# A change to a kernel

A Trainium2 kernel in Tile for eight cores. Each change is traced through the code before it is run; then its result is given, and at the end why.

## The inputs

From the reference program:

~~~python
kernel_name = 'mk_decoder_preln_d1_seqx_r4_ea51df'
~~~

The reference program's inputs, by name, type and shape, before any split over the cores:

~~~text
x: bfloat16 [4, 1024, 256]
ctx_1024: bfloat16 [4, 64, 256]
L0_attn_W_qkv: bfloat16 [256, 768]
L0_attn_b_qkv: bfloat16 [768]
L0_attn_W_out: bfloat16 [256, 256]
L0_attn_b_out: bfloat16 [256]
L0_xattn_Wq: bfloat16 [256, 256]
L0_xattn_bq: bfloat16 [256]
L0_xattn_Wk: bfloat16 [256, 256]
L0_xattn_bk: bfloat16 [256]
L0_xattn_Wv: bfloat16 [256, 256]
L0_xattn_bv: bfloat16 [256]
L0_xattn_Wo: bfloat16 [256, 256]
L0_xattn_bo: bfloat16 [256]
L0_ffn_W_fc: bfloat16 [1024, 256]
L0_ffn_ln_w: bfloat16 [1024]
L0_ffn_ln_b: bfloat16 [1024]
L0_ffn_W_proj: bfloat16 [256, 1024]
~~~

## The kernel

This version passes the check below.

~~~python
import numpy as np
import concourse.bass as bass
from concourse import mybir
F32 = mybir.dt.float32
BF16 = mybir.dt.bfloat16
ACTF = mybir.ActivationFunctionType
ALU = mybir.AluOpType
AXX = mybir.AxisListType.X
P = 128
E = 256
H = 16
D = 16
HID = 1024
LN_EPS = 1e-5
ALL8 = ("core_a", "core_b", "hbm")
def input_shard_spec():
    return {
        "x": (("core_a", "core_b"), "hbm", None),
        "ctx_1024": (("core_a", "core_b"), None, None),
        "L0_ffn_W_fc": (ALL8, None),
        "L0_ffn_W_proj": (None, ALL8),
        "L0_ffn_ln_w": (ALL8,),
        "L0_ffn_ln_b": (ALL8,),
    }
def peer(arm, src_rank, dst_rank):
    from concourse.libnrt import PhysicalAddress, get_dma_mask_from_physical, logical_to_physical_core_id
    base = arm.logical - arm.logical % 8
    src = logical_to_physical_core_id(base + src_rank, arm.node_id_4)
    dst = logical_to_physical_core_id(base + dst_rank, arm.node_id_4)
    pa = PhysicalAddress.from_phys(dst, node_id=arm.node_id_4)
    return pa.pnc, pa.rid, get_dma_mask_from_physical(src, dst)
def kernel(tc, ins, outs):
    from contextlib import ExitStack
    with ExitStack() as st:
        build(tc, ins, outs[0], st)
def build(tc, ins, out, st):
    nc = tc.nc
    V, A, T, G = nc.vector, nc.scalar, nc.tensor, nc.gpsimd
    cpool = st.enter_context(tc.tile_pool(name="const", bufs=1))
    wpool = st.enter_context(tc.tile_pool(name="work", bufs=2))
    ppool = st.enter_context(tc.tile_pool(name="probs", bufs=8))
    psS = st.enter_context(tc.tile_pool(name="psS", bufs=2, space=bass.MemoryType.PSUM))
    psO = st.enter_context(tc.tile_pool(name="psO", bufs=1, space=bass.MemoryType.PSUM))
    psM = st.enter_context(tc.tile_pool(name="psM", bufs=2, space=bass.MemoryType.PSUM))
    def misc(shape, dt=F32):
        return psM.tile(shape, dt, name="misc")
    def bigp(shape):
        return psS.tile(shape, F32, name="S")
    def const(shape, dt, name):
        return cpool.tile(shape, dt, name=name)
    A.preload_act_table_set("natural_log_exp_and_others")
    xv = ins["x"][0].rearrange("(p t) d -> p t d", t=4)
    xt = [const([P, n, E], BF16, f"xt{i}") for i, n in enumerate((1, 1, 2))]
    xs = [xt[0][:, 0, :], xt[1][:, 0, :], xt[2][:, 0, :], xt[2][:, 1, :]]
    hm = np.zeros((P, 140), np.float32)
    hm[:, :128] = np.eye(P)
    for p in range(P):
        hm[p, 128 + p // 16] = 1.0
        hm[p, 136 + p // 16 % 4] = 1.0
    import ml_dtypes
    cst_d = nc.inline_tensor(hm.astype(ml_dtypes.bfloat16), name="cst_d")
    cst = const([P, 140], BF16, "cst")
    ident = cst[:, 0:128]
    wq = ins["L0_attn_W_qkv"][:, :].rearrange("(k p) n -> p k n", p=P)
    wqkv = [const([P, 2, E], BF16, f"wqkv{i}") for i in range(3)]
    borow = const([1, E], BF16, "borow")
    nc.sync.dma_start(out=xt[0][:], in_=xv[:, 0:1, :])
    A.dma_start(out=wqkv[0][:], in_=wq[:, :, 0:256])
    nc.sync.dma_start(out=cst[:], in_=cst_d[:, :])
    bqc = const([P, 2], BF16, "bqc")
    A.dma_start(out=bqc[:], in_=ins["L0_attn_b_qkv"][0:256].rearrange("(c p) -> p c", p=P))
    nc.sync.dma_start(out=xt[1][:], in_=xv[:, 1:2, :])
    A.dma_start(out=wqkv[1][:], in_=wq[:, :, 256:512])
    nc.sync.dma_start(out=xt[2][:], in_=xv[:, 2:4, :])
    nc.sync.dma_start(out=wqkv[2][:], in_=wq[:, :, 512:768])
    epsc = const([P, 1], F32, "epsc")
    V.memset(epsc[:], LN_EPS)
    mhalf = const([P, 2], F32, "mhalf")
    ones_b = const([P, P], BF16, "ones_b")
    V.memset(ones_b[:], 1.0)
    ones_f = const([P, P], F32, "ones_f")
    scr = const([P, 512], BF16, "scr")
    V.memset(scr[:], 0.0)
    b2row = const([P, E], BF16, "b2row")
    bqf = const([P, 2], F32, "bqf")
    KV = [const([P, 2, 528], BF16, f"KV{g}") for g in range(4)]
    def Kap(t, c):
        return KV[t // 2][:, t % 2, c * P:(c + 1) * P]
    def Vap(t):
        return KV[t // 2][:, t % 2, 256:528].rearrange("p (h e) -> p h e", e=17)
    mask4 = const([P, 4, P], BF16, "mask4")
    mask8 = const([P, 8, P], BF16, "mask8")
    xnT = [const([P, 2, P], BF16, f"xnT{u}") for u in range(4)]
    Qm = [const([P, 2, 4, P], BF16, f"Qm{u}") for u in range(4)]
    QT = [const([P, 2, P], BF16, f"QT{u}") for u in range(4)]
    def rstd_pool(var, n, rs=None, eps=True):
        if rs is None:
            rs = wpool.tile([P, n], F32, name="ln_rs")
        if eps:
            ve = wpool.tile([P, n], F32, name="ln_ve")
            V.tensor_scalar(ve[:], var, LN_EPS, None, ALU.add)
            var = ve[:]
        G.tensor_tensor(rs[:], var, mhalf[:, :n], ALU.pow)
        return rs
    def stats(t, mv):
        bs = wpool.tile([P, 6], F32, name="u_bs")
        V.bn_stats(bs[:], xs[t])
        V.bn_aggr(mv, bs[:])
    def rstd_act(mv, n):
        lg = wpool.tile([P, n], F32, name="u_lg")
        A.activation(lg[:], mv, ACTF.Ln, bias=epsc[:])
        rs = wpool.tile([P, n], F32, name="u_rs")
        A.activation(rs[:], lg[:], ACTF.Exp, scale=-0.5)
        return rs
    def unit_norm(t, mean, rs):
        xn = wpool.tile([P, E], BF16, name="u_xn")
        V.tensor_scalar(xn[:], xs[t], mean, rs, ALU.subtract, ALU.mult)
        return xn
    def unit_T(t, xn):
        tp = misc([P, 2, P], BF16)
        for k in range(2):
            T.transpose(tp[:, k, :], xn[:, k * P:(k + 1) * P], ident)
        V.tensor_copy(xnT[t][:], tp[:])
    def unit_q(t, q):
        for c in range(2):
            for k in range(2):
                T.matmul(q[:, c * P:(c + 1) * P], lhsT=wqkv[0][:, k, c * P:(c + 1) * P], rhs=xnT[t][:, k, :],
                         start=(k == 0), stop=(k == 1))
    def unit_k(t, kk):
        for c in range(2):
            for k in range(2):
                T.matmul(kk[:, c * P:(c + 1) * P], lhsT=wqkv[1][:, k, c * P:(c + 1) * P], rhs=xnT[t][:, k, :],
                         start=(k == 0), stop=(k == 1))
    def unit_v(t):
        v = misc([P, E])
        for k in range(2):
            T.matmul(v[:], lhsT=xnT[t][:, k, :], rhs=wqkv[2][:, k, :], start=(k == 0), stop=(k == 1))
        V.tensor_copy(Vap(t)[:, :, 0:16], v[:].rearrange("p (h d) -> p h d", d=16))
    def qmask(u, c):
        V.tensor_tensor(Qm[u][:, c], QT[u][:, c, :].unsqueeze(1).to_broadcast([P, 4, P]), mask4[:], ALU.mult)
    def load_w(name):
        t = const([P, 2, E], BF16, "w_" + name)
        nc.sync.dma_start(out=t[:], in_=ins[name][:, :].rearrange("(k p) n -> p k n", p=P))
        return t
    fcs = const([P, E], BF16, "fcs")
    nc.sync.dma_start(out=fcs[:], in_=ins["L0_ffn_W_fc"][:, :])
    pjs = const([P, 2, P], BF16, "pjs")
    nc.sync.dma_start(out=pjs[:], in_=ins["L0_ffn_W_proj"][:, :].rearrange("(k p) h -> p k h", p=P))
    wout = load_w("L0_attn_W_out")
    ctxt = const([64, E], BF16, "ctxt")
    nc.sync.dma_start(out=ctxt[:], in_=ins["ctx_1024"][0])
    wk2 = load_w("L0_xattn_Wk")
    wq2 = load_w("L0_xattn_Wq")
    wv2 = load_w("L0_xattn_Wv")
    wo2 = load_w("L0_xattn_Wo")
    cols = const([P, 6], BF16, "cols")
    lnwb = const([P, 2], BF16, "lnwb")
    G.dma_start(out=cols[:, 0:2], in_=ins["L0_attn_b_qkv"][512:768].rearrange("(c p) -> p c", p=P))
    boutb = const([P, E], BF16, "boutb")
    G.dma_start(out=boutb[:], in_=ins["L0_attn_b_out"][:].unsqueeze(0).to_broadcast([P, E]))
    G.dma_start(out=lnwb[:, 0:1], in_=ins["L0_ffn_ln_w"][:].unsqueeze(1))
    G.dma_start(out=lnwb[:, 1:2], in_=ins["L0_ffn_ln_b"][:].unsqueeze(1))
    def late_loads():
        G.dma_start(out=cols[:, 2:4], in_=ins["L0_xattn_bv"][:].rearrange("(c p) -> p c", p=P))
        G.dma_start(out=cols[:, 4:6], in_=ins["L0_xattn_bq"][:].rearrange("(c p) -> p c", p=P))
        G.dma_start(out=borow[:], in_=ins["L0_xattn_bo"][:].unsqueeze(0))
    W = {}
    def transpose_w(src, name):
        dst = const([P, 2, E], BF16, name)
        tp = misc([P, 2, E], BF16)
        for o in range(2):
            for k in range(2):
                T.transpose(tp[:, k, o * P:(o + 1) * P], src[:, o, k * P:(k + 1) * P], ident)
        V.tensor_copy(dst[:], tp[:])
        return dst
    def prep_x():
        lr = const([P, 2, P], BF16, "lr")
        sc = const([P, 2], F32, "bsc")
        V.tensor_scalar(sc[:], cols[:, 0:2], 1.0 / 16.0, None, ALU.mult)
        for k in range(2):
            V.tensor_scalar(lr[:, k, :], ones_b[:], sc[:, k:k + 1], None, ALU.mult)
        yield 0, .5, 2
        bp = misc([P, E])
        for k in range(2):
            T.matmul(bp[:], lhsT=lr[:, k, :], rhs=wout[:, k, :], start=(k == 0), stop=(k == 1))
        b1 = const([P, E], F32, "b1")
        V.tensor_tensor(b1[:], bp[:], boutb[:], ALU.add)
        W["b1"] = b1
        yield .26, .33, 1
        ctxT = const([P, 2, 2, 64], BF16, "ctxT")
        ctp = misc([P, 2, 64], BF16)
        for k in range(2):
            T.transpose(ctp[:, k, :], ctxt[:, k * P:(k + 1) * P], cst[0:64, 0:64])
        V.tensor_copy(ctxT[:], ctp[:].unsqueeze(2).to_broadcast([P, 2, 2, 64]))
        yield .25, .2, 1
        wkT = transpose_w(wk2, "wkT")
        yield .26, .33, 1
        K2m = const([P, 2, 8, 64], BF16, "K2m")
        k2 = misc([P, 2, 64])
        for c in range(2):
            for k in range(2):
                T.matmul(k2[:, c, :], lhsT=wkT[:, k, c * P:(c + 1) * P], rhs=ctxT[:, k, 0, :],
                         start=(k == 0), stop=(k == 1))
        k2s = const([P, 2, 64], BF16, "k2s")
        V.tensor_copy(k2s[:], k2[:])
        yield .16, .15, 1
        for c in range(2):
            V.tensor_tensor(K2m[:, c], k2s[:, c, :].unsqueeze(1).to_broadcast([P, 8, 64]),
                            mask8[:, :, 0:64], ALU.mult)
            yield 0, .34, 1
        W["wqT"] = transpose_w(wq2, "wqT")
        W["bq2"] = const([P, 2], F32, "bq2f")
        V.tensor_copy(W["bq2"][:], cols[:, 4:6])
        W["K2m"] = K2m
        yield .26, .4, 1
        wvT = transpose_w(wv2, "wvT")
        yield .26, .33, 1
        v2 = misc([P, E])
        for k in range(2):
            T.matmul(v2[:], lhsT=ctxT[:, k, :, :], rhs=wvT[:, k, :], start=(k == 0), stop=(k == 1))
        v2v = v2[:].rearrange("p (pr two d) -> p pr two d", two=2, d=16)
        for i in range(2):
            hs = slice(64 * i, 64 * i + 64)
            V.tensor_copy(V2x[hs, :, i, 0:16], v2v[hs, :, i, :])
        W["V2ok"] = 1
        yield .26, .4, 1
        W["woT"] = transpose_w(wo2, "woT")
        yield .26, .33, 1
        bp = misc([1, E])
        for k in range(2):
            T.matmul(bp[:], lhsT=cols[:, 2 + k:3 + k], rhs=W["woT"][:, k, :], start=(k == 0), stop=(k == 1))
        V.tensor_tensor(b2row[0:1, :], bp[:], borow[:], ALU.add)
        W["b2"] = b2row
        yield .35, .33, 1
    V2x = const([P, 8, 2, 17], BF16, "V2x")
    xb = const([P, 4, E], BF16, "xb")
    asum = const([P, 2], F32, "asum")
    gall = const([P, 8, 2], F32, "gall")
    wsh = const([P, 770], BF16, "wsh")
    wts = const([P, 8, 770], BF16, "wts")
    lnwf = const([P, 2], F32, "lnwf")
    def prep_pool():
        G.memset(V2x[:], 0.0)
        for i in range(2):
            G.memset(V2x[64 * i:64 * i + 64, :, i, 16:17], 1.0)
        G.memset(wsh[:, 512:513], 1.0)
        G.memset(wsh[:, 513:514], -1.0)
        G.tensor_copy(lnwf[:], lnwb[:])
        yield 0, 0, 1
        while "b1" not in W:
            yield 0, 0, 1
        for t in range(4):
            G.tensor_tensor(xb[:, t, :], xs[t], W["b1"][:], ALU.add)
            yield 0, 0, 1
        W["xb"] = 1
    def prep_f(cc):
        V.tensor_reduce(asum[:, 0:1], fcs[:], AXX, ALU.add, apply_absolute_value=True)
        V.tensor_reduce(asum[:, 1:2], pjs[:].rearrange("p a b -> p (a b)"), AXX, ALU.add, apply_absolute_value=True)
        cc.remote_dma_broadcast_einops(gall[:].rearrange("p r w -> p r w"), asum[:], remote_sem=cc.sems[2],
                                       repeat="R p f -> S p R f")
        cc.wait_inc(cc.sems[2], 16, acquire=[gall[:]])
        yield 0, .7, 14
        gsum = const([P, 2], F32, "gsum")
        V.tensor_reduce(gsum[:], gall[:].rearrange("p r w -> p w r"), AXX, ALU.add)
        yield 0, .1, 1
        gm = misc([P, 2])
        T.matmul(gm[:], lhsT=ones_f[:], rhs=gsum[:], start=True, stop=True)
        thr = const([P, 2, 2], F32, "thr")
        V.tensor_scalar(thr[:, :, 0], gm[:], 1.0 / (HID * E), 1e-6, ALU.mult, ALU.add)
        V.tensor_scalar(thr[:, :, 1], thr[:, :, 0], -0.5, None, ALU.mult)
        V.tensor_scalar(thr[:, :, 0], thr[:, :, 0], 0.5, None, ALU.mult)
        yield .1, .4, 1
        tern = []
        for wi, w in enumerate((fcs[:], pjs[:].rearrange("p a b -> p (a b)"))):
            ta = const([P, E], BF16, f"ta{wi}")
            tb = const([P, E], BF16, f"tb{wi}")
            V.tensor_scalar(ta[:], w, thr[:, wi, 1:2], 1.0, ALU.is_ge, ALU.subtract)
            V.tensor_scalar(tb[:], w, thr[:, wi, 0:1], None, ALU.is_gt)
            V.tensor_tensor(tb[:], tb[:], ta[:], ALU.add)
            tern.append(tb)
            yield 0, .6, 2
        tp = misc([P, 2, 2, P], BF16)
        for wi in range(2):
            for k in range(2):
                T.transpose(tp[:, wi, k, :], tern[wi][:, k * P:(k + 1) * P], ident)
        V.tensor_copy(wsh[:, 0:256], tp[:, 0])
        wp0 = const([P, E], BF16, "wp0")
        V.tensor_copy(wp0[:], tp[:, 1])
        yield .26, .4, 1
        G.tensor_scalar(wsh[:, 256:512], wp0[:], lnwf[:, 0:1], None, ALU.mult)
        G.tensor_scalar(wsh[:, 514:770], wp0[:], lnwf[:, 1:2], None, ALU.mult)
        cc.remote_dma_broadcast_einops(wts[:], wsh[:], remote_sem=cc.sems[3], repeat="R p f -> S p R f")
        cc.wait_inc(cc.sems[3], 16, acquire=[wts[:]])
        yield 0, 0, 9
        wsum = const([P, 4, 512], F32, "wsum")
        for t in range(4):
            for k, o in ((0, 256), (1, 514)):
                G.tensor_tensor(wsum[:, t, k * E:(k + 1) * E], wts[:, 2 * t, o:o + 256], wts[:, 2 * t + 1, o:o + 256],
                                ALU.add)
                yield 0, 0, 1
        for a, c in ((0, 1), (2, 3), (0, 2)):
            for k in range(2):
                ks = slice(k * E, (k + 1) * E)
                G.tensor_tensor(wsum[:, a, ks], wsum[:, a, ks], wsum[:, c, ks], ALU.add)
                yield 0, 0, 1
        W["wsum"] = wsum
        yield 0, 0, 1
        for k in range(2):
            col_sum(k)
            yield .5, .35, 2
        for b in range(2):
            add_c0(b)
            yield 0, 0, 1
    def col_sum(k):
        for nm in ("c0", "cs")[k:k + 1]:
            cs = misc([P, E])
            T.matmul(cs[:], lhsT=ones_f[:], rhs=W["wsum"][:, 0, (1 - k) * E:(2 - k) * E], start=True, stop=True)
            W[nm] = const([P, E], F32, nm + "f")
            V.tensor_copy(W[nm][:], cs[:])
    rall = const([P, 8, H], F32, "rall")
    cnt = const([P, 2], F32, "cnt")
    def normalise(O, idx=None):
        Ov = O[:, 0:272].rearrange("p (h e) -> p h e", e=17)
        if idx is None:
            r = wpool.tile([P, H], F32, name="rl")[:]
        else:
            r = rall[:, idx, :]
        V.reciprocal(r, Ov[:, :, 16])
        ao = wpool.tile([P, E], BF16, name="ao")
        V.tensor_tensor(ao[:].rearrange("p (h d) -> p h d", d=16), Ov[:, :, 0:16],
                        r.unsqueeze(2).to_broadcast([P, H, D]), ALU.mult)
        return ao
    def o_sum(b):
        o = wpool.tile([P, 272], F32, name="osum")
        V.tensor_copy(o[:], Ob[b][1][:, 0:272])
        yield
        V.tensor_tensor(o[:], o[:], Ob[b][0][:, 0:272], ALU.add)
        yield o
    def count_safe(j, idxs):
        n = len(idxs) * H
        r = rall[:, idxs[0]:idxs[-1] + 1, :].rearrange("p a h -> p (a h)")
        ok = wpool.tile([P, n], F32, name=f"ok{j}")
        V.tensor_scalar(ok[:], r, 1e-22, None, ALU.is_ge)
        ok2 = wpool.tile([P, n], F32, name=f"okb{j}")
        V.scalar_tensor_tensor(ok2[:], r, 1e22, ok[:], ALU.is_le, ALU.mult, accum_out=cnt[:, j:j + 1])
    def safe_flag(tile):
        cm = tile[:, 130:131]
        for j in range(2):
            T.matmul(cm, lhsT=ones_f[:], rhs=cnt[:, j:j + 1], start=(j == 0), stop=(j == 1),
                     skip_group_check=True)
        V.tensor_scalar(flag[:], cm[0:1, :], P * 8 * H - 0.5, None, ALU.is_gt)
    flag = const([1, 1], mybir.dt.int32, "flag")
    def safe_transpose(p):
        tp = misc([P, 8, P], BF16)
        for i in range(8):
            T.transpose(tp[:, i, :], p[:, i * P:(i + 1) * P], ident)
        pT = wpool.tile([P, 8, P], BF16, name="pT")
        V.tensor_copy(pT[:], tp[:])
        return pT
    def recompute():
        ds = bass.ds
        qall = const([P, 8, P], BF16, "qall")
        qw = const([P, 16, P], BF16, "qw")
        osb = const([P, 16, 17], F32, "osb")
        xall = const([P, 4, E], F32, "xall")
        gall2 = const([P, 4, 8 * P], BF16, "gall2")
        xcall = const([P, 4, E], F32, "xcall")
        yall = const([P, 4, E], BF16, "yall")
        for u in range(4):
            V.tensor_copy(qall[:, 2 * u:2 * u + 2, :], QT[u][:])
        with tc.For_i(0, 4) as b:
            for c in range(2):
                for g in range(2):
                    V.tensor_tensor(qw[:, c * 8 + g * 4:c * 8 + g * 4 + 4, :],
                                    qall[:, ds(b * 2 + c, 1), :].to_broadcast([P, 4, P]),
                                    mask8[:, g * 4:g * 4 + 4, :], ALU.mult)
            with tc.For_i(0, 16) as h:
                S = bigp([P, 8 * P])
                for kb in range(8):
                    T.matmul(S[:, kb * P:(kb + 1) * P], lhsT=qw[:, ds(h, 1), :].rearrange("p a q -> p (a q)"),
                             rhs=KV[kb // 2][:, kb % 2, ds((h // 8) * P, P)], start=True, stop=True)
                m = wpool.tile([P, 1], F32, name="rmax")
                V.tensor_reduce(m[:], S[:], AXX, ALU.max)
                V.tensor_scalar(m[:], m[:], -1.0, None, ALU.mult)
                p = wpool.tile([P, 8 * P], BF16, name="psafe")
                A.activation(p[:], S[:], ACTF.Exp, bias=m[:])
                pT = safe_transpose(p)
                o = misc([P, 17])
                for kb in range(8):
                    T.matmul(o[:], lhsT=pT[:, kb, :], rhs=KV[kb // 2][:, kb % 2, ds(h * 17 + 256, 17)],
                             start=(kb == 0), stop=(kb == 7))
                V.tensor_copy(osb[:, ds(h, 1), :].rearrange("p a e -> p (a e)"), o[:])
            aoT = transpose_act(normalise(osb[:].rearrange("p h e -> p (h e)")), "aoT", False)
            X = misc([P, E])
            T.matmul(X[:], lhsT=ident, rhs=xb[:, ds(b, 1), :].rearrange("p a e -> p (a e)"), start=True, stop=False,
                     skip_group_check=True)
            for k in range(2):
                T.matmul(X[:], lhsT=aoT[:, k, :], rhs=wout[:, k, :], start=False, stop=(k == 1), skip_group_check=True)
            mv, rs = ln_stats(X[:])
            q2T = x_q(transpose_act(ln_norm(X[:], mv, rs), "xn2T", False))
            S = bigp([P, 2, 512])
            for c in range(2):
                T.matmul(S[:, c, :], lhsT=q2T[:, c, :], rhs=W["K2m"][:, c].rearrange("p h m -> p (h m)"),
                         start=True, stop=True)
            Sv = S[:].rearrange("p c (h m) -> p (c h) m", m=64)
            m = wpool.tile([P, H], F32, name="xmax")
            V.tensor_reduce(m[:], Sv, AXX, ALU.max)
            sh = wpool.tile([P, H, 64], F32, name="xshift")
            V.tensor_tensor(sh[:], Sv, m[:].unsqueeze(2).to_broadcast([P, H, 64]), ALU.subtract)
            p = wpool.tile([P, 8 * P], BF16, name="psafe")
            A.activation(p[:], sh[:].rearrange("p h m -> p (h m)"), ACTF.Exp, scale=0.25)
            pT = safe_transpose(p)
            O2 = misc([P, 512])
            for pr in range(8):
                T.matmul(O2[:, pr * 34:(pr + 1) * 34], lhsT=pT[:, pr, :], rhs=V2x[:, pr, :, :],
                         start=(pr == 0), stop=True, skip_group_check=True)
            x_proj(X, transpose_act(normalise(O2), "ao2T", False))
            xv = xall[:, ds(b, 1), :].rearrange("p a e -> p (a e)")
            V.tensor_copy(xv, X[:])
            mv, rs = ln_stats(xv)
            xT = transpose_act(ln_norm(xv, mv, rs), "xn3s", False)
            xc = xcall[:, ds(b, 1), :].rearrange("p a e -> p (a e)")
            V.tensor_tensor(xc, xv, W["c0"][:], ALU.add)
            S = bigp([P, 8, P])
            for t in range(8):
                for k in range(2):
                    T.matmul(S[:, t, :], lhsT=wts[:, t, k * P:(k + 1) * P], rhs=xT[:, k, :],
                             start=(k == 0), stop=(k == 1))
            gs = wpool.tile([P, 8, P], BF16, name="gs")
            A.activation(gs[:].rearrange("p t q -> p (t q)"), S[:].rearrange("p t q -> p (t q)"), ACTF.Gelu)
            V.tensor_copy(gall2[:, ds(b, 1), :].rearrange("p a e -> p (a e)"), gs[:].rearrange("p t q -> p (t q)"))
            Gt["safe"] = gs
            y_stat("safe")
            y_main("safe")
            sm, rs = y_rs("safe")
            V.scalar_tensor_tensor(yall[:, ds(b, 1), :].rearrange("p a e -> p (a e)"), y_mid("safe", sm)[:], rs[:], xc,
                                   ALU.mult, ALU.add)
        for i in range(3):
            V.tensor_copy(Gt[i][:].rearrange("p t q -> p (t q)"), gall2[:, i, :])
            V.tensor_copy(x2c[i][:], xcall[:, i, :])
        V.tensor_copy(yout[0][:], yall[:, 0, :])
        return xall[:, 3, :]
    def evac(dst, src, tail):
        if tail:
            A.activation(dst, src, ACTF.Copy)
        else:
            V.tensor_copy(dst, src)
    def transpose_pe(src):
        tp = misc([P, 2, P], BF16)
        for k in range(2):
            T.transpose(tp[:, k, :], src[:, k * P:(k + 1) * P], ident)
        return tp
    def transpose_act(src, name, tail):
        tp = misc([P, 2, P], BF16)
        for k in range(2):
            T.transpose(tp[:, k, :], src[:, k * P:(k + 1) * P], ident)
        dst = wpool.tile([P, 2, P], BF16, name=name)
        evac(dst[:], tp[:], tail)
        return dst
    def ln_stats(src, mv=None, rs=None):
        bs = wpool.tile([P, 6], F32, name="c_bs")
        if mv is None:
            mv = wpool.tile([P, 2], F32, name="c_mv")
        V.bn_stats(bs[:], src)
        V.bn_aggr(mv[:], bs[:])
        return mv, rstd_pool(mv[:, 1:2], 1, rs)
    def ln_norm(src, mv, rs):
        xn = wpool.tile([P, E], BF16, name="c_xn")
        V.tensor_scalar(xn[:], src, mv[:, 0:1], rs[:], ALU.subtract, ALU.mult)
        return xn
    xn3T = [const([P, 2, P], BF16, f"xn3T{b}") for b in range(4)]
    x2c = [const([P, E], F32, f"x2c{b}") for b in range(4)]
    yout = [const([P, E], BF16, f"yout{b}") for b in range(4)]
    def chain(b):
        ao = normalise([*o_sum(b)][1], b)
        yield 0, 2.0, 1
        aoT = transpose_act(ao, "aoT", False)
        yield .13, .2, 1
        while "xb" not in W:
            yield 0, 0, 1
        pr = misc([P, E])
        for k in range(2):
            T.matmul(pr[:], lhsT=aoT[:, k, :], rhs=wout[:, k, :], start=(k == 0), stop=(k == 1))
        V.tensor_tensor(x2c[b][:], pr[:], xb[:, b, :], ALU.add)
        mv, rs = ln_stats(x2c[b][:])
        yield .26, .85, 2
        xn = ln_norm(x2c[b][:], mv, rs)
        yield 0, .45, 2 if b < 2 else 1
        xn2T = transpose_act(xn, "xn2T", False)
        yield .13, .2, 1
        while "K2m" not in W:
            yield 0, 0, 1
        q2T = x_q(xn2T)
        yield .26, .4, 1
        for hf in range(2):
            x_S(b, hf, q2T)
            if hf or b < 2:
                yield .26, 0, 1
        pts = [x_exp(b, hf) for hf in range(2)]
        yield -.4, 0, 1
        while "V2ok" not in W:
            yield 0, 0, 1
        for hf in range(2):
            x_PV(b, hf, pts[hf])
        yield .2, 0, 1
        ao2 = normalise(W["O2", b], 4 + b)
        yield 0, .6, 1
        ao2T = transpose_act(ao2, "ao2T", False)
        yield .13, .2, 1
        while "b2" not in W:
            yield 0, 0, 1
        pr = misc([P, E])
        T.matmul(pr[:], lhsT=ones_b[:], rhs=W["b2"][:], start=True, stop=False)
        for k in range(2):
            T.matmul(pr[:], lhsT=ao2T[:, k, :], rhs=W["woT"][:, k, :], start=False, stop=(k == 1))
        V.tensor_tensor(x2c[b][:], pr[:], x2c[b][:], ALU.add)
        mv, rs = ln_stats(x2c[b][:])
        yield .4, .85, 2 if b < 2 else 1
        xn3 = ln_norm(x2c[b][:], mv, rs)
        yield 0, .45, 2 if b < 2 else 1
        tp = misc([P, 2, P], BF16)
        for k in range(2):
            T.transpose(tp[:, k, :], xn3[:, k * P:(k + 1) * P], ident)
        V.tensor_copy(xn3T[b][:], tp[:])
        yield .13, .2, 1
    def x_proj(X, ao2T):
        T.matmul(X[:], lhsT=ones_b[:], rhs=W["b2"][:], start=False, stop=False, skip_group_check=True)
        for k in range(2):
            T.matmul(X[:], lhsT=ao2T[:, k, :], rhs=W["woT"][:, k, :], start=False, stop=(k == 1),
                     skip_group_check=True)
    def add_c0(b):
        G.tensor_tensor(x2c[b][:], x2c[b][:], W["c0"][:], ALU.add)
    def tail_chain(rest, osum3):
        b = 3
        ao = normalise(next(osum3), b)
        gelu(0)
        hidden(1, range(0, 3))
        aoT = transpose_act(ao, "aoT", False)
        rest(1)
        hidden(1, range(3, 8))
        gelu(1)
        X = psO.tile([P, 512], F32, name="O0")[:, 0:E]
        T.matmul(X[:], lhsT=ident, rhs=xb[:, b, :], start=True, stop=False, skip_group_check=True)
        for k in range(2):
            T.matmul(X[:], lhsT=aoT[:, k, :], rhs=wout[:, k, :], start=False, stop=(k == 1), skip_group_check=True)
        mv, rs = ln_stats(X[:])
        yM[0] = psO.tile([P, 512], F32, name="O1")[:]
        y_stat(0)
        sm0 = wpool.tile([P, 3], F32, name="sm")
        var0 = y_var(0, sm0)
        y_stat(1)
        keep_warm(yM[0], 22, 48)
        xn = ln_norm(X[:], mv, rs)
        rs0 = rstd_pool(var0[:], 1, eps=False)
        rest(1)
        y_main(0, range(0, 4))
        xn2T = transpose_act(xn, "xn2T", False)
        y_main(0, range(4, 7))
        var1 = y_var(1, sm1)
        q2T = x_q(xn2T)
        rest(99)
        add_c0(2)
        y_main(0, range(7, 8))
        S = bigp([P, 8, P])
        for hf in range(2):
            Stile["x", b, hf] = S[:, 4 * hf:4 * hf + 4, :]
        x_S(b, 0, q2T)
        x_S(b, 1, q2T)
        pt0 = x_exp(b, 0)
        pt1 = x_exp(b, 1)
        rstd_pool(var1[:], 1, rs1, eps=False)
        y_fin(0, y_mid(0, sm0), rs0)
        hidden(2)
        x_PV(b, 0, pt0)
        x_PV(b, 1, pt1)
        gelu(2)
        count_safe(0, range(0, 7))
        y_main(1)
        ao2 = normalise(W["O2", b], 7)
        count_safe(1, [7])
        tp = transpose_pe(ao2)
        ao2T = wpool.tile([P, 2, P], BF16, name="ao2T")
        V.tensor_copy(ao2T[:], tp[:])
        safe_flag(misc([P, 256]))
        x_proj(X, ao2T)
        keep_warm(bigp([P, 512]), 2, 256)
        y_mid(1, sm1, tt1)
        y_main(2)
        ln_stats(X[:], mv3, rs3)
        safe = nc.values_load(flag[:], min_val=0, max_val=1)
        with tc.If(safe, preferred_fallthrough_block=False) as guard:
            pass
        with guard.Else():
            V.tensor_copy(X[:], recompute())
            ln_stats(X[:], mv3, rs3)
            y_stat(1)
            y_rs(1, sm1, rs1)
            yM[1] = bigp([P, 512])
            y_main(1)
            y_mid(1, sm1, tt1)
            y_main(2)
        y_stat(2)
        xn3 = ln_norm(X[:], mv3, rs3)
        tp = transpose_pe(xn3)
        V.tensor_copy(xn3T[b][:], tp[:])
        pieces = (range(0, 2), range(2, 5), range(5, 8))
        yS[3] = [misc([P, 2, P]), bigp([P, 8, P]), bigp([P, 8, P])]
        Gt[3] = const([P, 8, P], BF16, "G3")
        for S, ts in zip(yS[3], pieces):
            for t in ts:
                for k in range(2):
                    T.matmul(S[:, t - ts[0], :], lhsT=wts[:, t, k * P:(k + 1) * P], rhs=xn3T[3][:, k, :],
                             start=(k == 0), stop=(k == 1))
        for S, ts in zip(yS[3], pieces):
            A.activation(Gt[3][:, ts[0]:ts[-1] + 1, :], S[:, 0:len(ts), :], ACTF.Gelu)
        y_fin(1, tt1, rs1)
        send([0], 4)
        send([1], 5)
        sm2, rs2 = y_rs(2)
        tt2 = y_mid(2, sm2)
        V.tensor_tensor(x2c[b][:], X[:], W["c0"][:], ALU.add)
        y_fin(2, tt2, rs2)
        send([2], 6)
        y_stat(3, range(0, 5))
        y_main(3, range(0, 1))
        y_stat(3, range(5, 8))
        y_main(3, range(1, 8))
        sm3, rs3b = y_rs(3)
        y_fin(3, y_mid(3, sm3), rs3b)
        send([3], 7)
    def x_q(xn2T):
        q2 = misc([P, 2, P])
        q2T = wpool.tile([P, 2, P], BF16, name="q2T")
        for c in range(2):
            for k in range(2):
                T.matmul(q2[:, c, :], lhsT=W["wqT"][:, k, c * P:(c + 1) * P], rhs=xn2T[:, k, :],
                         start=(k == 0), stop=(k == 1))
        V.tensor_tensor(q2T[:], q2[:], W["bq2"][:].unsqueeze(2).to_broadcast([P, 2, P]), ALU.add)
        return q2T
    def x_S(b, hf, q2T):
        if ("x", b, hf) not in Stile:
            Stile["x", b, hf] = misc([P, 4, P])[:]
        S = Stile["x", b, hf]
        for g in range(4):
            T.matmul(S[:, g, :], lhsT=W["K2m"][:, hf, 2 * g:2 * g + 2, :].rearrange("p h m -> p (h m)"),
                     rhs=q2T[:, hf, :], start=True, stop=True)
    def x_exp(b, hf):
        pt = wpool.tile([P, 4, P], BF16, name="pt2")
        A.activation(pt[:], Stile.pop(("x", b, hf)), ACTF.Exp, scale=0.25)
        return pt
    def x_PV(b, hf, pt):
        if hf == 0:
            W["O2t", b] = misc([P, 512])
        O2 = W["O2t", b]
        for j in range(4):
            pr = hf * 4 + j
            T.matmul(O2[:, pr * 34:(pr + 1) * 34], lhsT=pt[:, j, :], rhs=V2x[:, pr, :, :],
                     start=(pr == 0), stop=True, skip_group_check=True)
        if hf == 1:
            W["O2", b] = O2
    Gt, yS, yP, yM = {}, {}, {}, {}
    mv3, rs3, sm1, rs1, tt1 = (const([P, n], F32, nm) for n, nm in
                               ((2, "mv3"), (1, "rs3"), (3, "sm1"), (1, "rs1"), (E, "tt1")))
    def hidden(b, ts=range(8)):
        if (b, ts[0] // 4) not in yS:
            yS[b, ts[0] // 4] = S = bigp([P, 8, P])
            if len(ts) != 4:
                yS[b, 1] = S
        S = yS[b, ts[0] // 4]
        for t in ts:
            for k in range(2):
                T.matmul(S[:, t, :], lhsT=wts[:, t, k * P:(k + 1) * P], rhs=xn3T[b][:, k, :],
                         start=(k == 0), stop=(k == 1))
    def gelu(b):
        if b not in Gt:
            Gt[b] = const([P, 8, P], BF16, f"G{b}")
        g = Gt[b]
        for hf in range(2):
            hs = slice(hf * 4, hf * 4 + 4)
            A.activation(g[:, hs, :], yS[b, hf][:, hs, :], ACTF.Gelu)
    def y_stat(b, ts=range(8)):
        if ts[0] == 0:
            yP[b] = misc([P, 512])
        y = yP[b]
        g = Gt[b]
        for t in ts:
            T.matmul(y[:, 0:128], lhsT=g[:, t, :], rhs=g[:, t, :], start=(t == 0), stop=(t == 7),
                     skip_group_check=True)
            T.matmul(y[:, 128:130], lhsT=g[:, t, :], rhs=wts[:, t, 512:514], start=False, stop=(t == 7),
                     skip_group_check=True)
    def y_main(b, ts=range(8)):
        if b not in yM:
            yM[b] = bigp([P, 2, 512])[:, 0, :] if b == "safe" else psO.tile([P, 512], F32, name="O1")[:]
        g = Gt[b]
        for t in ts:
            T.matmul(yM[b][:, 0:256], lhsT=g[:, t, :], rhs=wts[:, t, 256:512], start=(t == 0), stop=(t == 7),
                     skip_group_check=True)
    def y_var(b, sm):
        y = yP[b]
        dg = wpool.tile([P, P], F32, name="dg")
        V.tensor_scalar(sm[:, 0:2], y[:, 128:130], 1.0 / HID, None, ALU.mult)
        V.scalar_tensor_tensor(dg[:], y[:, 0:128], 1.0 / HID, ident, ALU.mult, ALU.mult, accum_out=sm[:, 2:3])
        nm = wpool.tile([P, 1], F32, name="nm")
        V.tensor_scalar(nm[:], sm[:, 0:1], sm[:, 1:2], LN_EPS, ALU.mult, ALU.add)
        var = wpool.tile([P, 1], F32, name="var")
        V.tensor_tensor(var[:], nm[:], sm[:, 2:3], ALU.add)
        return var
    def y_rs(b, sm=None, rs=None):
        if sm is None:
            sm = wpool.tile([P, 3], F32, name="sm")
        return sm, rstd_pool(y_var(b, sm)[:], 1, rs, eps=False)
    def y_mid(b, sm, tt=None):
        if tt is None:
            tt = wpool.tile([P, E], F32, name="tt")
        V.scalar_tensor_tensor(tt[:], W["cs"][:], sm[:, 1:2], yM[b][:, 0:256], ALU.mult, ALU.add)
        return tt
    def y_fin(b, tt, rs):
        V.scalar_tensor_tensor(yout[b][:], tt[:], rs[:], x2c[b][:], ALU.mult, ALU.add)
    every = [const([P, 7, E], BF16, f"every{b}") for b in range(4)]
    ov = out[:, :, :].flatten_outer_dims().rearrange("(r p t) d -> p r t d", r=8, t=4)
    def send(blocks, sem):
        cc = W["cc"]
        for arm in tc.SwitchCoreId([mybir.EngineType.Pool, mybir.EngineType.SP], n=128):
            r = arm.logical % 8
            if r == 0:
                for b in blocks:
                    nc.sync.dma_start(out=ov[:, 0, b, :], in_=yout[b][:])
                n = len(blocks) * sum(bin(peer(arm, s, 0)[2]).count("1") for s in range(1, 8))
                cc.wait_inc(cc.sems[sem], n, acquire=[every[b][:] for b in blocks])
                for b in blocks:
                    nc.sync.dma_start(out=ov[:, 1:8, b, :], in_=every[b][:])
            else:
                pid, rid, mask = peer(arm, r, 0)
                for b in blocks:
                    cc.remote_dma(every[b][:, r - 1, :], yout[b][:], remote_sem=cc.sems[sem],
                                  pid=pid, routing_id=rid, dma_engine_mask=mask)
    tiles = [(b, kb, c) for b in range(4) for kb in range(8) for c in range(2)]
    Stile = {}
    Ob = {}
    def emit_S(i, fill=0):
        b, kb, c = tiles[i]
        S = bigp([P, 2, 512])
        for g in range(2 if fill else 0):
            rows = slice(64 * g, 64 * g + 64)
            T.matmul(S[:, g, 0:fill], lhsT=Kap(kb, c)[rows], rhs=scr[rows, 0:fill], start=True, stop=True)
        for g in range(2):
            rows = slice(64 * g, 64 * g + 64)
            T.matmul(S[:, g, :], lhsT=Kap(kb, c)[rows], rhs=Qm[b][rows, c].rearrange("p h q -> p (h q)"),
                     start=True, stop=True)
        Stile[i] = S
    def emit_exp(i):
        pt = ppool.tile([P, 8, P], BF16, name="pt")
        A.activation(pt[:].rearrange("p h q -> p (h q)"), Stile.pop(i)[:].rearrange("p g n -> p (g n)"), ACTF.Exp)
        return pt
    def emit_PV(i, pt):
        b, kb, c = tiles[i]
        if b not in Ob:
            Ob[b] = [psO.tile([P, 512], F32, name=f"O{g}") for g in range(2)]
        first, last = i % 16 == 0, i % 16 >= 14
        for j in range(8):
            h = c * 8 + j
            for g in range(2 if i < 62 else 1):
                rows = slice(64 * g, 64 * g + 64) if i < 62 else slice(0, P)
                T.matmul(Ob[b][g][:, h * 17:h * 17 + 17], lhsT=pt[rows, j, :], rhs=Vap(kb)[rows, h, :],
                         start=(first and j == 0), stop=last, skip_group_check=True)
    class Lane:
        def __init__(self, gen, start=0, force=False, urgent=False):
            self.gen, self.ready, self.force, self.urgent, self.live = gen, start, force, urgent, True
        def step(self):
            try:
                c = next(self.gen)
                return c
            except StopIteration:
                self.live = False
                return None
    class Side:
        def __init__(self):
            self.lanes, self.pe, self.dve, self.spent = [], 0.5, 1.0, 0
        def pump(self, i):
            self.pe = min(self.pe + .4, .45)
            self.spent = 0
            self.dve = min(self.dve + 0.85, 1.0)
            for l in self.lanes:
                while l.live and l.ready <= i and (l.force or l.urgent and i >= 46 or (self.pe > 0 and self.dve > 0)):
                    c = l.step()
                    if c is not None:
                        self.pe -= c[0]
                        self.spent += max(c[0], 0)
                        self.dve -= c[1]
                        l.ready = i + c[2]
            self.lanes = [l for l in self.lanes if l.live]
        def drain(self, n):
            while self.lanes and n > 0:
                n -= 1
                self.lanes[0].step()
                self.lanes = [l for l in self.lanes if l.live]
    def qmasks(u):
        for c in range(2):
            qmask(u, c)
            yield 0, .34, 1
    def qpart(t):
        q = misc([P, E])
        unit_q(t, q)
        for c in range(2):
            V.tensor_scalar(QT[t][:, c, :], q[:, c * P:(c + 1) * P], bqf[:, c:c + 1], None, ALU.add)
    def kpart(t):
        kk = misc([P, E])
        unit_k(t, kk)
        V.tensor_copy(KV[t // 2][:, t % 2, 0:256], kk[:])
    def keep_warm(out, n, width):
        for _ in range(n):
            T.matmul(out[:, 0:width], lhsT=scr[:, 0:P], rhs=scr[:, 0:width], start=True, stop=True)
    def startup():
        wu = bigp([P, 2, 512])
        keep_warm(wu[:, 0, :], 74, 48)
        G.tensor_copy(mask4[:], cst[:, 136:140].unsqueeze(2).to_broadcast([P, 4, P]))
        for g in range(2):
            G.memset(KV[g][:, :, 256:528].rearrange("p s (h e) -> p s h e", e=17)[:, :, :, 16:17], 16.0)
        G.memset(mhalf[:], -0.5)
        G.memset(ones_f[:], 1.0)
        G.memset(b2row[:], 0.0)
        G.tensor_copy(mask8[:], cst[:, 128:136].unsqueeze(2).to_broadcast([P, 8, P]))
        mv = const([P, 4, 2], F32, "mv")
        stats(0, mv[:, 0, :])
        rs0 = rstd_act(mv[:, 0, 1:2], 1)
        V.tensor_copy(bqf[:], bqc[:])
        xn0 = unit_norm(0, mv[:, 0, 0:1], rs0[:])
        stats(1, mv[:, 1, :])
        rs1 = rstd_act(mv[:, 1, 1:2], 1)
        unit_T(0, xn0)
        q = misc([P, E])
        unit_q(0, q)
        for c in range(2):
            A.activation(QT[0][:, c, :], q[:, c * P:(c + 1) * P], ACTF.Identity, bias=bqf[:, c:c + 1])
        kk = misc([P, E])
        unit_k(0, kk)
        stats(2, mv[:, 2, :])
        stats(3, mv[:, 3, :])
        A.activation(KV[0][:, 0, 0:256], kk[:], ACTF.Copy)
        rs = rstd_act(mv[:, 2:4, 1], 2)
        qmask(0, 0)
        keep_warm(wu[:, 1, :], 28, 48)
        xn1 = unit_norm(1, mv[:, 1, 0:1], rs1[:])
        emit_S(0)
        qmask(0, 1)
        unit_T(1, xn1)
        kk = misc([P, E])
        unit_k(1, kk)
        emit_S(1)
        xn2 = unit_norm(2, mv[:, 2, 0:1], rs[:, 0:1])
        V.tensor_copy(KV[0][:, 1, 0:256], kk[:])
        xn3 = unit_norm(3, mv[:, 3, 0:1], rs[:, 1:2])
        unit_T(2, xn2)
        return xn3
    def units(cc, xn3):
        unit_v(0)
        kpart(2)
        yield .52, .66, 1
        unit_T(3, xn3)
        unit_v(1)
        pair_send(cc, 0)
        yield .4, .5, 1
        kpart(3)
        yield .26, .33, 1
        unit_v(2)
        yield .26, .33, 1
        unit_v(3)
        pair_send(cc, 1)
        late_loads()
        yield .26, .33, 1
    def qlane(u):
        qpart(u)
        yield .26, .5, 1
        yield from qmasks(u)
    def pair_send(cc, g):
        for arm in tc.SwitchCoreId([ENG.Pool], n=128):
            r = arm.logical % 8
            pid, rid, mask = peer(arm, r, r ^ 1)
            cc.remote_dma(KV[2 + g][:].rearrange("p s n -> p (s n)"), KV[g][:].rearrange("p s n -> p (s n)"),
                          remote_sem=cc.sems[g], pid=pid, routing_id=rid, dma_engine_mask=mask)
            cc.wait_inc(cc.sems[g], bin(peer(arm, r ^ 1, r)[2]).count("1"), acquire=[KV[2 + g][:]])
    ENG = mybir.EngineType
    shared = [KV[2], KV[3], gall, wts] + every
    with tc.collective(replica_groups=[list(range(8))], shared_outs=[e[:] for e in shared], sems=8) as cc:
        with tc.manual_schedule(engines={ENG.PE, ENG.Activation, ENG.DVE, ENG.Pool}):
            side = Side()
            W["cc"] = cc
            un = Lane(units(cc, startup()), 0, True)
            pf = Lane(prep_f(cc), 9)
            side.lanes = [un, Lane(prep_pool(), 6, True), Lane(qlane(1), 5, True), Lane(qlane(2), 20),
                          Lane(qlane(3), 36), Lane(prep_x(), 6), pf]
            pvq = []
            def pv():
                i, pt = pvq.pop(0)
                emit_PV(i, pt)
                if i % 16 == 15 and i < 63:
                    l = Lane(chain(i // 16), i + (5 if i < 47 else 4), urgent=i == 47)
                    side.dve -= l.step()[1]
                    side.lanes.insert(len(side.lanes) - (1 if side.lanes and side.lanes[-1].gen is pf.gen else 0), l)
            for i in range(64):
                pvq.append((i, emit_exp(i)))
                if i + 2 < 64:
                    emit_S(i + 2, max(0, min(512, int(450 - 1800 * side.spent)) // 32 * 32))
                if i % 16 == 0 and i > 0:
                    pv()
                elif i % 16 >= 2 or i < 16 and i > 0:
                    for _ in range(2 if len(pvq) > 2 else 1):
                        pv()
                if i < 62:
                    side.pump(i)
                elif i == 62:
                    while len(pvq) > 1:
                        pv()
                    osum3 = o_sum(3)
                    next(osum3)
                    hidden(0, range(0, 2))
            while len(pvq) > 1:
                pv()
            hidden(0, range(2, 4))
            pv()
            hidden(0, range(4, 8))
            tail_chain(side.drain, osum3)
~~~

## The check

Each version is built for the chip and then run in the instruction-level simulator with its race detector on. The run must end, and the outputs must be finite and agree with the reference within bounds. A version can fail by a data race, a semaphore race, a deadlock, NaN or inf, wrong values, a read of memory that it has not written, or a refusal by the build. The simulator fills memory that was never written with NaN and refuses most reads of bytes that still belong to an earlier tile. Tile gives a tile its slot at its first write; tiles of one tag take their slots in the order in which the code first writes them, while other ready work may be reordered; a deadlock over slots is found when the kernel is built. The race detector takes semaphore waits and drains, with what follows from them, as order. Queue order serves between TensorE's matmuls and transposes, except in the row-tile case below; on another engine it does not order a compute instruction's write after an earlier compute instruction's read, whatever the distance. It also counts as data races, when nothing orders them, two engines on one PSUM bank and 32-partition quadrant, reads included; two matmuls from different row tiles of one tiling mode into one bank and quadrant; and two Pool instructions in which different Q7 cores both read or both write the same 16 partitions, the cores being counted from each operand's start partition. A wait on an engine's compute instruction covers its earlier compute instructions. Most reads of SBUF or PSUM bytes last written under another tensor's name are refused, padding included.

## Change 1, to the kernel above

~~~diff
--- before.py
+++ after.py
@@ -97,9 +97,8 @@
         if rs is None:
             rs = wpool.tile([P, n], F32, name="ln_rs")
         if eps:
-            ve = wpool.tile([P, n], F32, name="ln_ve")
-            V.tensor_scalar(ve[:], var, LN_EPS, None, ALU.add)
-            var = ve[:]
+            G.scalar_tensor_tensor(rs[:], var, LN_EPS, mhalf[:, :n], ALU.add, ALU.pow)
+            return rs
         G.tensor_tensor(rs[:], var, mhalf[:, :n], ALU.pow)
         return rs
     def stats(t, mv):
~~~

### Trace

1. One hunk, in `rstd_pool`.
   - Removed: `ve = wpool.tile([P, n], F32, name="ln_ve")`, the line `V.tensor_scalar(ve[:], var, LN_EPS, None, ALU.add)` and the rebinding `var = ve[:]`.
   - Added: `G.scalar_tensor_tensor(rs[:], var, LN_EPS, mhalf[:, :n], ALU.add, ALU.pow)` and an early `return rs`.
   - Touched: the tag `ln_ve` (two slots, now gone), `rs`, the caller's `var`, and `mhalf`. No PSUM bank or explicit semaphore appears.

2. Which calls take the branch? `ln_stats` ends with `rstd_pool(mv[:, 1:2], 1, rs)`, so `eps` is True and n = 1. `rstd_pool(var0[:], 1, eps=False)`, the `var1` call and `y_rs` pass False, and keep `G.tensor_tensor(rs[:], var, mhalf[:, :n], ALU.pow)`. Startup uses `rstd_act` and is untouched. The new path is therefore reached by `chain` (twice per block for b = 0, 1, 2), by `tail_chain` (X, then `mv3`/`rs3`) and by `recompute`.

3. Does a Pool instruction now read PSUM, which GpSimd cannot access by the Trainium skill's PSUM page? `var` is `mv[:, 1:2]`. `mv` is either the `c_mv` tile of `wpool` or `mv3` of `cpool`, both SBUF F32. The PSUM source X is read only by `V.bn_stats(bs[:], src)`. `rs` is `ln_rs` in `wpool` or `rs3` in `cpool`; `mhalf` is a const. Every operand is SBUF [128, 1] F32, with element-aligned starts (`mv` column 1 is 4 bytes in).

4. Values: the old pair gave (var + 1e-5) and then raised it to -0.5. Elsewhere `V.scalar_tensor_tensor(tt[:], W["cs"][:], sm[:, 1:2], yM[b][:, 0:256], ALU.mult, ALU.add)` shows the form (in0 op0 scalar) op1 in1. The new call thus means (var + 1e-5) pow mhalf, with mhalf = -0.5 from `G.memset(mhalf[:], -0.5)`. The order of the operands is right; a reversed power would need another argument order.

5. Who writes the bytes read? `mv` is written by `V.bn_aggr(mv[:], bs[:])` just before, under its own name. The wait that the Pool op had on `ve` becomes a wait on `bn_aggr`, which Tile derives from the tile access. `mhalf` is written in startup on Pool with the same start partition 0, so core k writes and reads its own 16 partitions. `ln_norm` on DVE then waits for `rs` as before.

6. Slots: `c_mv` gains a Pool reader. At the next use of the same slot, the `bn_aggr` there takes a release that includes the Pool read. That Pool op depends on an earlier `bn_aggr` and on the release of `rs`, as the old `tensor_tensor` did through `ve`, and it stands in the same place in Pool's order, so no new cycle is closed. For `mv3`, the guarded Else branch rewrites it after the first read; `ln_stats(X[:], mv3, rs3)` in Else is again a tracked write after read. Removing `ln_ve` only frees space.

7. Same-engine order on DVE: the removed line was between `bn_aggr` and `xn`'s operation. `ln_norm` reads `mv[:, 0:1]` as a pointer scalar, written earlier on DVE. It also needs `rs` from Pool, and Pool itself waited for `bn_aggr`, so the value has landed.

8. Is the instruction legal on Pool? Elsewhere the kernel issues `scalar_tensor_tensor` only on V (`count_safe`, `y_var`, `y_mid`, `y_fin`, `recompute`). On G it issues `tensor_tensor`, `tensor_scalar`, `tensor_copy` and `memset`. The pow itself runs on Pool as the op of a `tensor_tensor`. The fused form asks Pool for a two-op instruction with an immediate, a second tensor and pow as op1. The Trainium skill does not say whether GpSimd has this form; its VectorE page names it only in connection with the Vector checks. The printed code neither shows it accepted nor shows a refusal.

9. Weighing: data flow, value order, memory, slots and waits all come out sound in steps 3 to 7. The only exposed point is the new opcode and engine pair of step 8, met at the build, before any run. A data race or wrong values has no line to support it. The forecast leans slightly to a refusal by the build, with a pass nearly as likely.

Verdict before the run: the build refuses it (chance of passing: 45 in 100).

### Result

The version was refused by the build.

~~~text
ValueError: I-1528: Engine Pool is invalid for TensorScalarPtr instruction. Must be DVE. A scalar_tensor_tensor runs only on the Vector engine (DVE), and the compiler refuses the program. Use nc.vector.scalar_tensor_tensor
~~~

## Trying a fix

Step 8 found it: the I-1528 refusal of TensorScalarPtr on engine Pool, DVE required, is the added `G.scalar_tensor_tensor` in `rstd_pool`. The repair must keep the epsilon add off DVE and without `ln_ve`, using Pool forms the kernel already issues: `tensor_scalar`, then `tensor_tensor`.

~~~diff
--- before.py
+++ after.py
@@ -98,6 +98,6 @@
             rs = wpool.tile([P, n], F32, name="ln_rs")
         if eps:
-            G.scalar_tensor_tensor(rs[:], var, LN_EPS, mhalf[:, :n], ALU.add, ALU.pow)
-            return rs
+            G.tensor_scalar(rs[:], var, LN_EPS, None, ALU.add)
+            var = rs[:]
         G.tensor_tensor(rs[:], var, mhalf[:, :n], ALU.pow)
         return rs
~~~

The refused form is gone, and the add and the power both stay on Pool. `rs` holds var + 1e-5 and is then raised to -0.5 in place, as `wsum` is already updated in place on Pool; both operands start at partition 0, so each core meets only its own partitions. No tile is added. The remaining risk is an immediate scalar in `G.tensor_scalar`, where the printed calls pass a column; that seems small. Chance of passing: 91 in 100.

The patched version passed the check.

The run confirms that Pool accepts `G.tensor_scalar` with an immediate and that the in-place power on `rs` passes the check; it does not cover a chip, where the patched version was not run. The patch cures the fault: the refused form is gone, and `ln_ve` and the DVE add stay removed. It gives up the fusion into one instruction, since Pool now issues two. No other printed line has the slip.

## Why change 1 failed

A `scalar_tensor_tensor` runs only on the Vector engine, a rule that the builder enforces by engine and instruction. Operands, shapes and ordering play no part. Before the change the add stood on DVE as `V.tensor_scalar(ve[:], var, LN_EPS, None, ALU.add)`, Pool did only the two-input `G.tensor_tensor(rs[:], var, mhalf[:, :n], ALU.pow)`, and every `scalar_tensor_tensor` was on `V`.

The trace in hindsight. The forecast was right, and step 8 decided it. Read literally, the remark in step 3 that X is read only by `V.bn_stats(bs[:], src)` holds only inside `ln_stats`: `ln_norm(X[:], mv, rs)` reads X as well, also on DVE, so the conclusion that Pool reads no PSUM stands. The lean in step 9 was a guess about the build, and the message settled it. The message names the engine for the instruction, and not `ALU.pow`, as the trouble. Steps 3 to 7 were not put to a run for the failing version, which was refused by the build. The patched version, with the same `var`, `mhalf` and `rs` on Pool, passed the check, which agrees with their conclusions but tests none of them alone.

To carry over. When an edit fuses two operations and moves the result to another engine, check that the fused instruction exists on that engine; here Pool ran `tensor_tensor` with pow, but the builder allows `scalar_tensor_tensor` only on DVE.
